# A change to a kernel

A Trainium2 kernel in raw Bass. Each change is traced through the code before it is run; then its result is given, and at the end why.

## The inputs

From the reference program:

~~~python
kernel_name = 'mk_adaln_d2_jaxref_r8_7abfa1'
~~~

The reference program's inputs, by name, type and shape:

~~~text
L0_attn_x: float32 [1, 1024, 256]
L0_attn_Wq: float32 [256, 256]
L0_attn_bq: float32 [256]
L0_attn_Wk: float32 [256, 256]
L0_attn_bk: float32 [256]
L0_attn_Wv: float32 [256, 256]
L0_attn_bv: float32 [256]
L0_attn_Wg: float32 [256, 256]
L0_attn_bg: float32 [256]
L0_attn_Wo: float32 [256, 256]
L0_attn_bo: float32 [256]
L0_ffn_gate_W_packed: int32 [2048, 128]
L0_ffn_gate_scales: float32 [2048, 8]
L0_ffn_up_W_packed: int32 [2048, 128]
L0_ffn_up_scales: float32 [2048, 8]
L0_ffn_down_W_packed: int32 [256, 1024]
L0_ffn_down_scales: float32 [256, 64]
L0_c: float32 [1, 256]
L0_wmod: float32 [256, 1536]
L1_attn_Wq: float32 [256, 256]
L1_attn_bq: float32 [256]
L1_attn_Wk: float32 [256, 256]
L1_attn_bk: float32 [256]
L1_attn_Wv: float32 [256, 256]
L1_attn_bv: float32 [256]
L1_attn_Wo: float32 [256, 256]
L1_attn_bo: float32 [256]
L1_ffn_ln1_w: float32 [256]
L1_ffn_ln2_w: float32 [256]
L1_ffn_Wq: float32 [256, 256]
L1_ffn_Wk: float32 [256, 256]
L1_ffn_Wv: float32 [256, 256]
L1_ffn_Wo: float32 [256, 256]
L1_ffn_A: float32 [256, 16]
L1_ffn_B: float32 [16, 1024]
L1_ffn_W_in_base: float32 [1024, 256]
L1_ffn_W_up_base: float32 [1024, 256]
L1_ffn_W_down: float32 [256, 1024]
L1_c: float32 [1, 256]
L1_wmod: float32 [256, 1536]
~~~

## The kernel

This version passes the check below. Parts that the changes do not touch are left out, as marked.

~~~python
from contextlib import ExitStack
import numpy as np
import concourse.bass as bass
from concourse import mybir
ALU = mybir.AluOpType
ACT = mybir.ActivationFunctionType
AX = mybir.AxisListType.X
F32 = mybir.dt.float32
F32R = mybir.dt.float32r
BF16 = mybir.dt.bfloat16
I32 = mybir.dt.int32
U16 = mybir.dt.uint16
P = 128
T = 1024
D = 256
H = 16
DH = D // H
NT = T // P
KC = D // P
HALF = 512
NH = T // HALF
CHUNK = 64
F0, F1 = 2048, 1024
FC = (F0 // P, F1 // P)
FC_BASE = (0, F0 // P)
R = 16
# ... lines 27 to 40 stand in the diff
def is_diag(c, kt):
    return kt // 4 == c
WT_BANK = (6, 7, 6, 7, 6, 6, 7, 0, 1, 6, 7, 0)
# ... lines 44 to 93 stand in the diff
    ctx = ExitStack()
    with ctx:
        def sb(name, shape, dt=F32):
            return ctx.enter_context(nc.sbuf_tensor(name, shape, dt))
        def sem(name):
            return ctx.enter_context(nc.semaphore(name))
        def overlay(*groups):
            made, most, size = [], 0, {F32: 4, F32R: 4, I32: 4, BF16: 2, U16: 2}
            for group in groups:
                with ExitStack() as e:
                    made.append([e.enter_context(nc.sbuf_tensor(*x)) for x in group])
                most = max(most, sum(int(np.prod(x[1][1:])) * size[x[2]] for x in group))
            sb("hold_" + groups[0][0][0], [P, most // 4], F32)
# ... lines 107 to 121 left out
        (wmod0, raw0), (wmod1,), (parts, vp), (b_hi, m_hi) = overlay(
            [("wmod0", [P, KC, 1536], F32), ("raw0", [P, 5, KC, D], F32)],
            [("wmod1", [P, KC, 1536], F32)],
            [("parts", [P, 2, 3, T], BF16), ("vp", [P, NT, H, 32], F32)],
            [("b_hi", [P, F1], F32R), ("m_hi", [P, T], F32R)])
        raw = sb("raw", [P, 4, KC, D])
        ((packed, wf_hi, wf_lo, wd, nib, sgn, dbl, r16, gl, it, it_hi, it_lo), (_, v1, g, qT, cum, km), (nat,),
         (qr, kr)) = overlay(
            [("packed", [P, 3 * F0], I32), ("wf_hi", [P, 2, 6 * P], F32R), ("wf_lo", [P, 2, 6 * P], F32R),
             ("wd", [P, 2, 6 * P], F32), ("nib", [P, 2, 3 * P], U16), ("sgn", [P, 2, 3 * P], U16),
             ("dbl", [P, 2, 3 * P], BF16), ("r16", [P, 3 * P], U16), ("gl", [P, 2, HALF], F32),
             ("it", [P, 2, HALF], F32), ("it_hi", [P, 2, HALF], F32R), ("it_lo", [P, 2, HALF], F32R)],
# ... lines 134 to 136 left out
            [("qr", [P, H, T], BF16), ("kr", [P, H, T], BF16)])
        (qk,), (pt,), (parts3,) = overlay([("qk", [P, NT, 2 * D], F32)], [("pt", [P, 4, 2, HALF], F32)],
                                          [("parts3", [P, 2, 3, T], BF16)])
        part_sets = [[parts[:, 0], parts[:, 1], other[:, 0], other[:, 1]] for other in (parts2, parts3)]
        t1 = sb("t1", [P, 2, HALF])
        t2 = sb("t2", [P, 2, HALF])
# ... lines 143 to 147 left out
        rope_c = sb("rope_c", [P, 2, NT, DH])
        rope_s = sb("rope_s", [P, 2, NT, DH])
# ... lines 150 to 164 left out
        ident = sb("ident", [P, P])
        identb = sb("identb", [P, P], BF16)
        ones = sb("ones", [P, P])
        bd = sb("bd", [P, VW])
# ... lines 169 to 178 stand in the diff
        a_rep = sb("a_rep", [P, KC, 96])
        a_hi = sb("a_hi", [P, KC, 96], F32R)
        a_lo = sb("a_lo", [P, KC, 96], F32R)
        woa = sb("woa", [P, KC, 96])
        b_raw = sb("b_raw", [P, F1])
        psum = ctx.enter_context(nc.psum_tensor("psum", [P, 8, HALF], F32))
        bank = [psum[:, i, :] for i in range(8)]
        scr = nc.dram_tensor("parts_scratch", [4, P, 3, T], BF16, kind="Internal").ap()
        names = """ld_x ld_vec ld_wmod0 ld_wmod0b ld_raw0 ld_bias ld_rope ld_packed ld_scales ld_wmod1
# ... lines 188 to 195 left out
            qt sp_h sp_r sp_m sp_l pw qr_ld0 qr_ld1 qr_ld2 qr_ld3 vp_e
            p1_s p1_mx m_max m_step m_t m_c m_ld0 m_ld1 s2 ex pv ob ot at_r
# ... lines 198 to 201 left out
        S = {n: sem(n) for n in names}
        block = ctx.enter_context(nc.Block())
        @block.sync
        def _(sp):
            def load(dst, src, s):
                sp.dma_start(dst, src).then_inc(S[s], 16)
# ... lines 208 to 210 left out
            for i, n in enumerate(["L0_c", "L1_c"]):
                load(vrow[2 * i:2 * i + 2, :], a[n].rearrange("o (c p) -> (o c) p", p=P), "ld_vec")
            for i, n in enumerate(["L0_attn_bo", "L1_attn_bv", "L1_attn_bo", "L1_ffn_ln1_w", "L1_ffn_ln2_w"]):
# ... lines 214 to 216 left out
            for i, n in enumerate("qkvgo"):
# ... lines 218 to 238 left out
            for i, n in enumerate("qkvo"):
                load(raw[:, i], a[f"L1_attn_W{n}"].rearrange("(o p) k -> p o k", p=P), "ld_raw1")
            load(a_nat[:, :, :], a["L1_ffn_A"].rearrange("(o p) r -> p o r", p=P), "ld_a")
            sp.wait_ge(S["b_zero"], 1)
            for i in range(3):
                load(b_raw[32 * i:32 * i + R, :], a["L1_ffn_B"], "ld_b")
            sp.wait_ge(S["mod_mm"], 2)
            load(wmod1[:, :, :], a["L1_wmod"].rearrange("(c p) n -> p c n", p=P), "ld_wmod1")
# ... lines 247 to 278 stand in the diff
                         a[f"L1_ffn_{n}"][f * P:(f + 1) * P, :], f"nat{f}")
                load(nat[:, 2 * F0 + f * D:2 * F0 + (f + 1) * D].rearrange("p (o k) -> p o k", o=KC),
                     a["L1_ffn_W_down"][:, f * P:(f + 1) * P].rearrange("(o p) k -> p o k", p=P), f"nat{f}")
            xout = out.rearrange("o (t p) d -> p (o t) d", p=P)
            for v in range(4):
                sp.wait_ge(S["x_upd"], 12 + v + 1)
                sp.dma_start(xout[:, 2 * v:2 * v + 2, :], x[:, 2 * v:2 * v + 2, :]).then_inc(S["out_done"], 16)
            sp.wait_ge(S["out_done"], 64)
        @block.tensor
        def _(pe):
            def mm3(dst, st_hi, st_lo, mv_hi, mv_lo, first, last):
                pe.matmul(dst, st_hi, mv_hi, start=first, stop=False)
                pe.matmul(dst, st_hi, mv_lo, start=False, stop=False)
                return pe.matmul(dst, st_lo, mv_hi, start=False, stop=last)
# ... lines 293 to 301 left out
            def layer_norm(n):
                for u in range(4):
                    half, dt = divmod(u, 2)
# ... lines 305 to 311 left out
            def token_major(t, dst, c0, c1):
                for kc in range(KC):
                    m = mm3(dst, h_hi[:, kc, t * P:(t + 1) * P], h_lo[:, kc, t * P:(t + 1) * P],
                            w_hi[:, kc, c0:c1], w_lo[:, kc, c0:c1], kc == 0, kc == KC - 1)
                return m
            def attention_transposes(k):
                for u in range(4):
                    half, dt = divmod(u, 2)
# ... lines 320 to 324 left out
            def out_projection(k):
                for u in range(4):
                    half, dt = divmod(u, 2)
# ... lines 328 to 526 left out
            for w in range(8):
                dt, is_k, half = w // 4, (w // 2) % 2, w % 2
# ... lines 529 to 531 left out
                for j in range(4):
                    c0 = is_k * D + dt * P
                    m = pe.transpose(bank[w % 4][:, j * P:(j + 1) * P], qk[:, 4 * half + j, c0:c0 + P], ident[:, :])
                m.then_inc(S["qt"], 1)
            def attention(l):
                pe.wait_ge(S["sp_r"], 8 * l + 8)
                pe.wait_ge(S["vp_e"], 8 * l + 8)
                pe.wait_ge(S["kr_ones"], 1)
                pe.wait_ge(S["const_ok"], 1)
                def bank_free(before):
                    if before is None:
# ... lines 543 to 600 stand in the diff
                                          start=kt == 0, stop=kt == 4 * c + 3)
                        m.then_inc(S["pv"], 2)
                    elif what == "out":
                        n = 8 * l + i
                        pe.wait_ge(S["ob"], n + 1)
                        bank_free(at[1])
# ... lines 607 to 613 stand in the diff
            for i in range(2):
                pe.wait_ge(S["at_e"], 4 + i + 1)
                weight(9 + i, raw[:, i])
            out_projection(1)
# ... lines 618 to 642 left out
            for w in range(8):
                dt, is_k, half = w // 4, (w // 2) % 2, w % 2
# ... lines 645 to 647 left out
                tok = slice(half * HALF, (half + 1) * HALF)
                for kc in range(KC):
                    c0 = is_k * D + dt * P
                    m = mm3(bank[w % 4][:, :], w_hi[:, kc, c0:c0 + P], w_lo[:, kc, c0:c0 + P],
                            h_hi[:, kc, tok], h_lo[:, kc, tok], kc == 0, kc == KC - 1)
                m.then_inc(S["qt"], 1)
# ... lines 654 to 681 left out
        def _(act):
# ... lines 683 to 689 left out
            def layer_norm_mod(n):
                l, second = divmod(n, 2)
                act.wait_ge(S["mod_ok"], (1, 2, 3, 3)[n])
                for u in range(4):
                    half, dt = divmod(u, 2)
                    act.wait_ge(S["ln_t"], 4 * n + u + 1)
                    act.activation(hT[:, dt, half * HALF:(half + 1) * HALF], bank[u][:, :], ACT.Identity,
                                   scale=onep[:, l, 6 * second + 2 + dt:6 * second + 3 + dt],
                                   bias=mod[:, l, 6 * second + dt:6 * second + dt + 1]).then_inc(S["ln_f"], 1)
            def attention_out(k):
                for u in range(4):
                    half, dt = divmod(u, 2)
                    act.wait_ge(S["att_t"], 4 * k + u + 1)
                    b, dst = bank[(6, 7, 0, 1)[u]], attT[k][:, dt, half * HALF:(half + 1) * HALF]
                    if k == 1:
                        q = act.activation(dst, b[:, :], ACT.Identity, bias=vec[:, 3, dt:dt + 1])
                    else:
                        q = act.copy(dst, b[:, :])
                    q.then_inc(S["at_e"], 1)
            def projected(k):
                act.wait_ge(S["mod_ok"], k + 2)
                for u in range(4):
                    half, dt = divmod(u, 2)
                    act.wait_ge(S["wo_m"], 4 * k + u + 1)
                    act.activation(y[:, dt, half * HALF:(half + 1) * HALF], bank[2 + u][:, :], ACT.Identity,
                                   scale=gate[:, k, 4 + dt:5 + dt], bias=gbo[:, k, dt:dt + 1]).then_inc(S["ysem"], 1)
            def v_copy(l):
                for t in range(NT):
# ... lines 718 to 720 left out
                    act.copy(vp[:, t, :, 0:DH], bank[5 + 2 * (t % 2)][:, 0:D].rearrange("p (h d) -> p h d", h=H)
                             ).then_inc(S["vp_e"], 1)
            def split(l):
                def middle(w):
                    act.wait_ge(S["sp_r"], 8 * l + w + 1)
                    n, half = divmod(w, 2)
                    act.copy(part_sets[l][n][:, (1, 2)[n % 2], half * HALF:(half + 1) * HALF], rest[:, w % 2, :]
                             ).then_inc(S["sp_m"], 1)
                for w in range(9):
                    if w < 8:
                        n, half = divmod(w, 2)
                        act.wait_ge(S["qt"], 8 * l + w + 1)
                        if l == 1:
                            act.wait_ge(S["pw"], 16 * (n + 1))
                        act.copy(part_sets[l][n][:, (0, 1)[n % 2], half * HALF:(half + 1) * HALF], bank[w % 4][:, :]
# ... lines 736 to 738 left out
            def mlp_operand_hi(u):
                half, dt = divmod(u, 2)
                act.wait_ge(S["h_f"], u + 1)
                act.copy(h_hi[:, dt, half * HALF:(half + 1) * HALF], t2[:, u % 2, :]).then_inc(S["h_hi_s"], 1)
# ... lines 743 to 751 stand in the diff
                        b = 4 + 2 * at[0]
                        act.activation(pt[:, n % 4, :, 0:w], psum[:, b:b + 2, 0:w], ACT.Exp, scale=0.25
                                       ).then_inc(S["ex"], 1)
# ... lines 755 to 770 stand in the diff
            def mlp_weights_hi(f, i):
                n = FC_BASE[f] + i
                if n >= 2:
                    act.wait_ge(S["fdn"], 2 * (n - 1))
                for k, (b, c0, c1) in enumerate([(6, 0, 512), (7, 512, 768)]):
                    act.wait_ge(S["wf_t"], 2 * n + k + 1)
                    act.copy(wf_hi[:, i % 2, c0:c1], bank[b][:, 0:c1 - c0]).then_inc(S["wf_h"], 1)
            def mlp(f, func):
                units = 2 * FC[f]
                for n in range(units + 1):
                    N = 2 * FC_BASE[f] + n
                    if n < units:
# ... lines 783 to 789 left out
                        act.copy(it_hi[:, N % 2, :], it[:, N % 2, :]).then_inc(S["it_h"], 1)
# ... lines 791 to 793 left out
            act.copy(vec[:, :, :], bank[4][:, 0:7 * KC].rearrange("p (i c) -> p i c", c=KC)).then_inc(S["vec_ok"], 1)
# ... lines 795 to 806 left out
            for t in range(NT):
                act.wait_ge(S["q_t"], t + 1)
                act.copy(qT[:, :, t * P:(t + 1) * P], bank[t % 2][:, 0:D].rearrange("p (c k) -> p c k", c=KC)
# ... lines 810 to 820 left out
            for u in range(4):
                half, dt = divmod(u, 2)
# ... lines 823 to 836 left out
            act.copy(woa[:, :, :], bank[1][:, 0:192].rearrange("p (c k) -> p c k", c=KC)).then_inc(S["woa_ok"], 1)
# ... lines 838 to 847 left out
            for half in range(2):
                act.wait_ge(S["rb_m"], half + 1)
                act.copy(rb[:, half * HALF:(half + 1) * HALF], bank[4 + half][:, :]).then_inc(S["rb_ok"], 1)
            for u in range(4):
                half, dt = divmod(u, 2)
                act.wait_ge(S["a_f"], u + 1)
                act.copy(h_hi[:, dt, half * HALF:(half + 1) * HALF], t2[:, u % 2, :]).then_inc(S["a_hi_s"], 1)
# ... lines 855 to 869 left out
        def _(ve_):
            dve = ve_
            def weight_lo(i, n, off):
                dve.wait_ge(S["wt_hi"], i + 1)
                dve.tensor_tensor(w_lo[:, :, off:off + D], bank[WT_BANK[i]][:, :].rearrange("p (c k) -> p c k", c=KC),
                                  w_hi[:, :, off:off + D].bitcast(F32), ALU.subtract).then_inc(S["wt_lo"], 1)
# ... lines 876 to 885 left out
            def layer_norm(n):
# ... lines 887 to 891 left out
                for t in range(NT):
                    dve.tensor_scalar(xn[:, t, :], x[:, t, :], mv[:, t, 0:1], rs[:, t:t + 1],
                                      ALU.subtract, ALU.mult).then_inc(S["ln_xn"], 1)
            def halves(n):
                for u in range(5):
# ... lines 897 to 901 left out
                    if u >= 1:
# ... lines 903 to 905 left out
                        dve.tensor_tensor(h_lo[:, dt, tok], hT[:, dt, tok], h_hi[:, dt, tok].bitcast(F32),
                                          ALU.subtract).then_inc(S["ln_hl"], 1)
# ... lines 908 to 914 left out
            def modulation_rest(l):
# ... lines 916 to 919 left out
                dve.tensor_scalar(gtmp[:, 1, l, :], mod[:, l, :], -1.0, None, ALU.mult).then_inc(S["mod_1"], 1)
# ... lines 921 to 958 left out
            def split(l):
                for w in range(9):
                    if w < 8:
                        n, half = divmod(w, 2)
# ... lines 963 to 965 left out
                        dve.tensor_tensor(rest[:, w % 2, :], bank[w % 4][:, :],
                                          part_sets[l][n][:, (0, 1)[n % 2], half * HALF:(half + 1) * HALF], ALU.subtract
                                          ).then_inc(S["sp_r"], 1)
                    if w >= 1:
                        n, half = divmod(w - 1, 2)
                        tok = slice(half * HALF, (half + 1) * HALF)
                        dve.wait_ge(S["sp_m"], 8 * l + w)
                        dve.tensor_tensor(part_sets[l][n][:, (2, 0)[n % 2], tok], rest[:, (w - 1) % 2, :],
                                          part_sets[l][n][:, (1, 2)[n % 2], tok], ALU.subtract).then_inc(S["sp_l"], 1)
            def scaled_product(u, w, f_sem, ok_sem, ok_base):
                half, dt = divmod(u, 2)
                tok = slice(half * HALF, (half + 1) * HALF)
# ... lines 978 to 980 left out
                dve.scalar_tensor_tensor(t2[:, u % 2, :], hT[:, dt, tok], vec[:, w, dt:dt + 1], rb[:, tok],
                                         ALU.mult, ALU.mult).then_inc(S[f_sem], 1)
            def scaled_low(u, hi_sem, ok_sem):
                half, dt = divmod(u, 2)
                tok = slice(half * HALF, (half + 1) * HALF)
                dve.wait_ge(S[hi_sem], u + 1)
                dve.tensor_tensor(h_lo[:, dt, tok], t2[:, u % 2, :], h_hi[:, dt, tok].bitcast(F32),
                                  ALU.subtract).then_inc(S[ok_sem], 1)
            def low_rank_halves():
# ... lines 990 to 992 left out
                dve.tensor_tensor(a_lo[:, :, :], a_rep[:, :, :], a_hi[:, :, :].bitcast(F32), ALU.subtract
                                  ).then_inc(S["ab"], 1)
                dve.wait_ge(S["ld_b"], 48)
                dve.wait_ge(S["pw"], 16 * 8)
                dve.tensor_copy(b_hi[0:96, :], b_raw[0:96, :]).then_inc(S["bst"], 1)
                dve.wait_ge(S["bst"], 1)
                dve.tensor_tensor(b_hi[32:64, :], b_raw[32:64, :], b_hi[32:64, :].bitcast(F32), ALU.subtract
                                  ).then_inc(S["bst"], 1)
            def mlp_operands(k):
# ... lines 1002 to 1004 left out
                elif k <= 8 and k % 2 == 1:
                    scaled_product(k // 2, 6, "h_f", "h_ok", 0)
                elif k <= 8:
                    scaled_low(k // 2 - 1, "h_hi_s", "h_ok")
# ... lines 1009 to 1030 stand in the diff
                            dve.wait_ge(S["att_w"], 8 + n)
                        b = bank[at[0]][:, :].rearrange("p (t h d) -> p t h d", t=4, h=4)
                        dve.reciprocal(rd[:, :, :], b[:, :, :, DH]).then_inc(S["at_r"], 1)
                        dve.wait_ge(S["at_r"], n + 1)
                        dve.tensor_tensor(att[:, 4 * c:4 * c + 4, 4 * gp * DH:4 * (gp + 1) * DH].rearrange(
                            "p t (h d) -> p t h d", h=4), b[:, :, :, 0:DH],
                            rd[:, :, :].unsqueeze(3).to_broadcast([P, 4, 4, DH]), ALU.mult).then_inc(S["att_w"], 1)
            def dequantise_bits(i):
# ... lines 1039 to 1047 left out
                for k, s in enumerate((6, 2)):
                    dve.tensor_scalar(nib[:, k, :], r16[:, :], s, 0x1C0, ALU.logical_shift_left, ALU.bitwise_and)
                for k, s in enumerate((12, 8)):
# ... lines 1051 to 1053 left out
            def dequantise_value(i):
# ... lines 1055 to 1057 left out
                dve.tensor_scalar(dbl[:, :, :], nib[:, :, :].bitcast(BF16), 2.0, -0.25, ALU.mult, ALU.add
# ... lines 1059 to 1065 left out
            def mlp_weights_lo(f, i):
# ... lines 1067 to 1069 left out
                for k, (b, c0, c1) in enumerate([(6, 0, 512), (7, 512, 768)]):
                    dve.wait_ge(S["wf_h"], 2 * n + k + 1)
                    dve.tensor_tensor(wf_lo[:, i % 2, c0:c1], bank[b][:, 0:c1 - c0],
                                      wf_hi[:, i % 2, c0:c1].bitcast(F32), ALU.subtract).then_inc(S["wf_l"], 1)
            def mlp(f):
                units = 2 * FC[f]
                for n in range(units):
# ... lines 1077 to 1079 left out
                    if N >= 2:
                        dve.wait_ge(S["it_l"], N - 1)
                    dve.tensor_tensor(it[:, N % 2, :], bank[5][:, :], gl[:, N % 2, :], ALU.mult).then_inc(S["it_s"], 1)
                    if n % 2 == 0 and n // 2 + 1 < FC[f]:
# ... lines 1084 to 1090 stand in the diff
            layer_norm(0)
            modulation_first()
            for i in range(4):
# ... lines 1094 to 1129 left out
            def normalise(t):
                dve.wait_ge(S["cr"], t + 1)
                b = bank[4 + t % 2][:, 0:2 * VW].rearrange("p (f e) -> p f e", f=2)
                dve.tensor_tensor(att[:, t, :].rearrange("p (f h d) -> p f h d", f=2, h=8),
                                  b[:, :, 0:P].rearrange("p f (h d) -> p f h d", h=8),
                                  rc[:, 1, :, :].unsqueeze(3).to_broadcast([P, 2, 8, DH]), ALU.mult
# ... lines 1136 to 1138 left out
            for c in range(16):
# ... lines 1140 to 1144 left out
                dst = cum[:, 0, :, :] if c == 0 else km[:, c % 2, :, :]
# ... lines 1146 to 1164 left out
            dve.tensor_scalar(scales[:, :, :, :], scales[:, :, :, :], 4.0, None, ALU.mult).then_inc(S["s4"], 1)
# ... lines 1166 to 1200 left out
            dve.tensor_scalar(ve[:, :], ss[:, :], 1.0 / D, 1e-6, ALU.mult, ALU.add).then_inc(S["ss_ve"], 1)
# ... lines 1202 to 1215 left out
            for half in range(2):
                dve.wait_ge(S["ha_m"], half + 1)
                dve.wait_ge(S["z_ok"], half + 1)
                dve.scalar_tensor_tensor(t2[0:96, half, :], t1[0:96, half, :], 0.1, bank[half][0:96, :],
                                         ALU.mult, ALU.mult).then_inc(S["mm_f"], 1)
# ... lines 1221 to 1234 left out
        def _(pool):
# ... lines 1236 to 1238 left out
            pool.memset(tri[:, :], 0.0).then_inc(S["idz"], 1)
# ... lines 1240 to 1243 left out
            pool.tensor_scalar(identb[:, :], ident[:, :], 1.0, None, ALU.mult).then_inc(S["ident_ok"], 1)
            blocks = bd[:, 0:P].rearrange("p (h d) -> p h d", d=DH)
            pool.affine_select(out=blocks, in_=blocks, compare_op=ALU.is_ge, fill=0.0, base=0,
                               pattern=[[-DH, 8], [0, DH]], channel_multiplier=1).then_inc(S["idz"], 1)
            pool.affine_select(out=bd[:, P:VW], in_=bd[:, P:VW], compare_op=ALU.is_ge, fill=0.0, base=0,
                               pattern=[[-DH, 8]], channel_multiplier=1).then_inc(S["idz"], 1)
# ... lines 1250 to 1254 left out
            pool.affine_select(out=bd[:, P:VW], in_=bd[:, P:VW], compare_op=ALU.is_ge, fill=0.0, base=DH - 1,
                               pattern=[[DH, 8]], channel_multiplier=-1).then_inc(S["const_ok"], 1)
            pool.memset(b_raw[0:96, :], 0.0).then_inc(S["b_zero"], 1)
            pool.memset(a_rep[:, :, :], 0.0).then_inc(S["a_rep_ok"], 1)
            def rope_sin(l, t):
# ... lines 1260 to 1262 left out
                for i in range(2):
                    if l == 0:
                        v = [z.rearrange("p (h j two) -> p h two j", h=2 * H, two=2) for z in (t2[:, t % 2, :], qk[:, t, :])]
                        s = rope_s[:, l, t, :].rearrange("p (j two) -> p two j", two=2)[:, i, :]
                    else:
                        v = [z.rearrange("p (h two j) -> p h two j", h=2 * H, two=2) for z in (t2[:, t % 2, :], qk[:, t, :])]
                        s = rope_s[:, l, t, :].rearrange("p (two j) -> p two j", two=2)[:, i, :]
                    q = pool.tensor_tensor(v[0][:, :, i, :], v[1][:, :, 1 - i, :],
                                           s.unsqueeze(1).to_broadcast([P, 2 * H, DH // 2]), ALU.mult)
# ... lines 1272 to 1277 left out
            for i in range(3):
                q = pool.tensor_scalar(a_rep[:, :, 32 * i:32 * i + R], a_nat[:, :, :], 1.0, None, ALU.mult)
            q.then_inc(S["a_rep_ok"], 1)
            pool.wait_ge(S["sg"], 1)
            for t in range(NT):
                pool.wait_ge(S["ca"], t + 1)
                pool.tensor_tensor(att[:, t, :], att[:, t, :], g[:, t, :], ALU.mult).then_inc(S["att_w"], 1)
            def mlp(f):
                def scale(i):
# ... lines 1287 to 1289 left out
                    for m in range(3):
                        src = nib[:, :, m * P:(m + 1) * P].bitcast(BF16).rearrange("p n (b j) -> p b j n", b=8)
                        q = pool.tensor_tensor(
                            wd[:, i % 2, m * D:(m + 1) * D].rearrange("p (b j n) -> p b j n", b=8, n=2), src,
                            scales[:, m, i, :].unsqueeze(2).unsqueeze(3).to_broadcast([P, 8, 16, 2]), ALU.mult)
# ... lines 1295 to 1301 left out
                for n in range(2 * FC[f]):
# ... lines 1303 to 1306 left out
                    pool.tensor_tensor(it_lo[:, N % 2, :], it[:, N % 2, :], it_hi[:, N % 2, :].bitcast(F32),
                                       ALU.subtract).then_inc(S["it_l"], 1)
# ... lines 1309 to 1312 left out
            for t in range(NT):
                rope_sin(1, t)
            pool.wait_ge(S["rp_t2"], 16)
            pool.memset(kr[PARTS_ROWS:PARTS_ROWS + 3, :, :].bitcast(F32),
# ... lines 1317 to 1338 stand in the diff
def rope_tables():
    f = np.float32
    cos, sin = np.zeros((2, T, DH), f), np.zeros((2, T, DH), f)
    inv = (f(1.0) / np.power(f(10000.0), np.arange(0, DH, 2, dtype=f) / f(DH))).astype(f)
# ... lines 1343 to 1345 left out
    theta = np.power(f(10000.0), f(-2.0) * np.arange(DH // 2, dtype=f) / f(DH)).astype(f)
# ... lines 1347 to 1372 left out
~~~

## The check

Each version is built for the chip and then run in the instruction-level simulator with its race detector on. The run must end, and the outputs must be finite and agree with the reference within bounds. A version can fail by a data race, a semaphore race, a deadlock, NaN or inf, wrong values, a read of memory that it has not written, or a refusal by the build. The simulator fills memory that was never written with NaN and refuses most reads of bytes that still belong to an earlier tile.

## Change 1, to the kernel above

~~~diff
--- before.py
+++ after.py
@@ -27,14 +27,24 @@
 VW = P + 8
 PARTS_ROWS = 96
 NEG = -1.0e30
-P1 = [(qt, ch) for qt in range(NT) for ch in range(qt // 4 + 1)]
-P2 = [(c, kt) for c in range(NH) for kt in range(4 * c + 4)]
+BLOCKS = [(0, 0), (0, 1), (1, 0), (1, 1), (2, 0), (2, 1), (3, 1), (3, 0)]
 GROUPS = H // 4
-P1_AHEAD = 56
-SPARE = GROUPS * len(P2) - 12
-ROWMAX_LAG = 6
-def p1_width(qt, ch):
-    return min(HALF, (qt + 1) * P - ch * HALF)
+def p1_banks():
+    banks = []
+    for blk, (g, c) in enumerate(BLOCKS):
+        for ch in range(c + 1):
+            for qt in range(4 * c, 4 * c + 4):
+                w = min(HALF, (qt + 1) * P - ch * HALF)
+                k = HALF // w
+                for h0 in range(0, 4, k):
+                    banks.append((blk, g, c, qt, ch, w, h0, k))
+    return banks
+BANKS = p1_banks()
+BANKS_END = [max(i for i, x in enumerate(BANKS) if x[0] == blk) + 1 for blk in range(len(BLOCKS))]
+STEPS = [(blk, g, c, kt) for blk, (g, c) in enumerate(BLOCKS) for kt in range(4 * c + 4)]
+STEPS_END = [max(i for i, x in enumerate(STEPS) if x[0] == blk) + 1 for blk in range(len(BLOCKS))]
+FULL = [blk for blk, (g, c) in enumerate(BLOCKS) if c == 1]
+SPARE = len(STEPS) - 12
 def p2_cols(c, kt):
     q0 = max(kt * P, c * HALF)
     return q0, (c + 1) * HALF - q0
@@ -44,50 +54,104 @@
 KV_BANK = (2, 3, 6)
 RING = 3
 def attention_order():
-    order, done, used = [], 0, 0
-    holder = [None] * RING
-    total = H * len(P1)
-    def in_ring(what, i):
-        nonlocal used
+    hop = 200.0
+    order, used = [], 0
+    holder, freed = [None] * RING, [0.0] * RING
+    pe = dve = act = 0.0
+    banks = scores = values = 0
+    maxima, outs = [], []
+    loaded = [None] * len(BLOCKS)
+    ex = {}
+    pair_free = [0.0, 0.0]
+    value_end = []
+    copied = 0.0
+    def in_ring(what, i, cost):
+        nonlocal used, pe
         b = used % RING
+        pe = max(pe, freed[b]) + cost
         order.append((what, i, b, holder[b]))
         holder[b] = (what, i)
         used += 1
-    def chunks(n):
-        nonlocal done
-        for _ in range(n):
-            if done < total:
-                in_ring("max", done)
-                done += 1
-                if done % len(P1) == ROWMAX_LAG and done > len(P1):
-                    in_ring("rowmax", done // len(P1) - 1)
-                if done == total:
-                    in_ring("rowmax", H - 1)
-    chunks(P1_AHEAD)
-    steps = GROUPS * len(P2)
-    pending = []
-    for i in range(steps + 1):
-        if i < steps:
-            order.append(("score", i, 0))
-        chunks(1)
-        if i < steps:
-            order.append(("score", i, 1))
-        chunks(1)
-        chunks(1)
-        if i >= 1:
-            order.append(("value", i - 1))
-        chunks(1)
-        for b in pending:
-            in_ring("out", b)
-        pending = []
-        if i >= 1:
-            g, s = divmod(i - 1, len(P2))
-            c, kt = P2[s]
-            if kt == 4 * c + 3:
-                order.append(("copy", 2 * g + c))
-                pending = [2 * g + c]
-    for b in pending:
-        in_ring("out", b)
+        return b
+    def ready_score():
+        if scores == 2 * len(STEPS):
+            return None
+        i, half = divmod(scores, 2)
+        blk = STEPS[i][0]
+        if loaded[blk] is None:
+            return None
+        t = max(pair_free[half], loaded[blk])
+        if i >= 2:
+            if values < i - 1:
+                return None
+            t = max(t, value_end[i - 2])
+        return t
+    def ready_value():
+        if values == len(STEPS) or (values, 1) not in ex:
+            return None
+        blk, _, c, kt = STEPS[values]
+        return max(ex[(values, 1)] + hop, copied if kt == 0 else 0.0)
+    while values < len(STEPS) or maxima or outs:
+        choice = []
+        ring = freed[used % RING]
+        if maxima:
+            choice.append((max(maxima[0][0], ring), 0, "rowmax"))
+        if outs:
+            choice.append((max(outs[0][0], ring), 1, "out"))
+        if banks < len(BANKS):
+            choice.append((ring, 2, "max"))
+        t = ready_value()
+        if t is not None:
+            choice.append((t, 3, "value"))
+        t = ready_score()
+        if t is not None:
+            choice.append((t, 4, "score"))
+        now = [x for x in choice if x[0] <= pe]
+        t, _, what = min(now, key=lambda x: x[1]) if now else min(choice)
+        pe = max(pe, t)
+        if what == "max":
+            blk, g, c, qt, ch, w, h0, k = BANKS[banks]
+            b = in_ring("max", banks, k * (w / 2.4 + 14 + 58 * (ch == qt // 4)))
+            dve = max(dve, pe + hop) + 157 + 1.04 * k * w
+            freed[b] = dve + hop
+            banks += 1
+            if banks == BANKS_END[blk]:
+                if c == 1:
+                    dve += 250
+                maxima.append((dve + 1700, blk))
+        elif what == "rowmax":
+            blk = maxima.pop(0)[1]
+            b = in_ring("rowmax", blk, 80)
+            act = max(act, pe + hop) + 255
+            freed[b] = act + hop
+            loaded[blk] = act + 3300
+        elif what == "out":
+            blk = outs.pop(0)[1]
+            b = in_ring("out", blk, 520)
+            dve = max(dve, pe + hop) + 700
+            freed[b] = dve + hop
+        elif what == "score":
+            i, half = divmod(scores, 2)
+            blk, g, c, kt = STEPS[i]
+            w = p2_cols(c, kt)[1]
+            pe += 2 * (w / 2.4 + 14 + 58 * is_diag(c, kt))
+            order.append(("score", i, half))
+            act = max(act, pe + hop) + 160 + 1.7 * w
+            ex[(i, half)] = act
+            pair_free[half] = act + hop
+            scores += 1
+        else:
+            blk, g, c, kt = STEPS[values]
+            w = p2_cols(c, kt)[1]
+            pe += 4 * w / 2.4 + 130
+            order.append(("value", values))
+            value_end.append(pe)
+            values += 1
+            if values == STEPS_END[blk]:
+                order.append(("copy", blk))
+                act = max(act, pe + hop) + 590
+                copied = act + hop
+                outs.append((copied, blk))
     return order
 ORDER = attention_order()
 def build(nc, a, out):
@@ -169,10 +233,10 @@
         minus1 = sb("minus1", [P, 1])
         tri = sb("tri", [P, P], BF16)
         rc = sb("rc", [P, 2, 2, 8])
-        mx = sb("mx", [P, 2, NT, 2])
-        m8 = sb("m8", [P, 2, NT])
-        mr = sb("mr", [P, NT])
-        m3 = sb("m3", [P, 2, 3, NT], BF16)
+        mx = sb("mx", [P, 2, 4, 4, 2])
+        m16 = sb("m16", [P, 2, 4, 4])
+        mr = sb("mr", [P, 4, 4])
+        m3 = sb("m3", [P, 2, 4, 3, 4], BF16)
         m3T = sb("m3T", [P, 2, P], BF16)
         rd = sb("rd", [P, 4, 4])
         a_nat = sb("a_nat", [P, KC, R])
@@ -247,32 +311,40 @@
             sp.wait_ge(S["wt_t"], 9)
             for i, n in enumerate("qkvo"):
                 load(raw[:, i], a[f"L1_ffn_W{n}"].rearrange("(o p) k -> p o k", p=P), "ld_raw2")
-            def spread(l, dt):
+            def parts_out(l, dt):
                 for is_k in range(2):
                     w2 = 2 * dt + is_k
                     sp.wait_ge(S["sp_l"], 2 * (4 * l + w2 + 1))
                     sp.dma_start(scr[w2], part_sets[l][w2][:, :, :]).then_inc(S["pw"], 16)
-                for four in range(2):
-                    for is_k, (dst, order) in enumerate([(qr, (0, 1, 0, 1, 0, 2)), (kr, (1, 1, 2, 2, 0, 1))]):
-                        w2 = 2 * dt + is_k
-                        if four == 0:
-                            sp.wait_ge(S["pw"], 16 * (4 * l + 2 * dt + 2))
-                        for slot, part in enumerate(order):
-                            sp.dma_start(dst[DH * slot:DH * (slot + 1), 8 * dt + 4 * four:8 * dt + 4 * four + 4, :],
-                                         scr[w2, 4 * DH * four:4 * DH * (four + 1), part, :].rearrange(
-                                             "(h d) t -> d h t", d=DH)).then_inc(S[f"qr_ld{2 * dt + four}"], 16)
-            def row_max(l, h):
-                n = H * l + h
+            def spread(l, gp):
+                dt, four = divmod(gp, 2)
+                if four == 0:
+                    sp.wait_ge(S["pw"], 16 * (4 * l + 2 * dt + 2))
+                for is_k, (dst, order) in enumerate([(qr, (0, 1, 0, 1, 0, 2)), (kr, (1, 1, 2, 2, 0, 1))]):
+                    for slot, part in enumerate(order):
+                        sp.dma_start(dst[DH * slot:DH * (slot + 1), 4 * gp:4 * gp + 4, :],
+                                     scr[2 * dt + is_k, 4 * DH * four:4 * DH * (four + 1), part, :].rearrange(
+                                         "(h d) t -> d h t", d=DH)).then_inc(S[f"qr_ld{gp}"], 16)
+            def row_max(l, blk):
+                n = len(BLOCKS) * l + blk
+                g, c = BLOCKS[blk]
                 sp.wait_ge(S["m_c"], n + 1)
-                sp.dma_start(qr[PARTS_ROWS:PARTS_ROWS + 3, h, :], m3T[0:3 * NT, h % 2, :]
-                             ).then_inc(S[f"m_ld{h % 2}"], 16)
+                for j in range(4):
+                    sp.dma_start(qr[PARTS_ROWS:PARTS_ROWS + 3, 4 * g + j, c * HALF:(c + 1) * HALF],
+                                 m3T[12 * j:12 * j + 12, n % 2, :]).then_inc(S[f"m_ld{n % 2}"], 16)
             for l in range(2):
-                for dt in range(2):
-                    spread(l, dt)
-                for h in range(H):
-                    row_max(l, h)
-            sp.wait_ge(S["s2"], 2 * 2 * GROUPS * len(P2))
-            sp.wait_ge(S["p1_s"], 2 * H * len(P1))
+                parts_out(l, 0)
+                spread(l, 0)
+                spread(l, 1)
+                parts_out(l, 1)
+                row_max(l, 0)
+                spread(l, 2)
+                row_max(l, 1)
+                spread(l, 3)
+                for blk in range(2, len(BLOCKS)):
+                    row_max(l, blk)
+            sp.wait_ge(S["s2"], 2 * 2 * len(STEPS))
+            sp.wait_ge(S["p1_s"], 2 * len(BANKS))
             for f in range(FC[1]):
                 for m, n in enumerate(["W_in_base", "W_up_base"]):
                     load(nat[:, m * F0 + f * D:m * F0 + (f + 1) * D],
@@ -543,58 +615,59 @@
                         return
                     what, i = before
                     if what == "max":
-                        pe.wait_ge(S["p1_mx"], H * len(P1) * l + i + 1)
+                        pe.wait_ge(S["p1_mx"], len(BANKS) * l + i + 1)
                     elif what == "rowmax":
-                        pe.wait_ge(S["m_c"], H * l + i + 1)
+                        pe.wait_ge(S["m_c"], len(BLOCKS) * l + i + 1)
                     else:
                         pe.wait_ge(S["att_w"], 8 * (l + 1) + i + 1)
+                groups = []
                 for what, i, *at in ORDER:
                     if what == "max":
-                        n = H * len(P1) * l + i
-                        h, (qt, ch) = i // len(P1), P1[i % len(P1)]
-                        w = p1_width(qt, ch)
+                        blk, g, c, qt, ch, w, h0, k = BANKS[i]
+                        if g not in groups:
+                            groups.append(g)
+                            pe.wait_ge(S[f"qr_ld{g}"], 16 * 12 * (l + 1))
+                        bank_free(at[1])
                         diag = ch == qt // 4
-                        if i % (4 * len(P1)) == 0:
-                            pe.wait_ge(S[f"qr_ld{h // 4}"], 16 * 12 * (l + 1))
-                        bank_free(at[1])
-                        b = bank[at[0]]
-                        m = pe.matmul(b[:, 0:w], qr[0:PARTS_ROWS, h, qt * P:(qt + 1) * P],
-                                      kr[0:PARTS_ROWS, h, ch * HALF:ch * HALF + w], start=True, stop=not diag)
-                        if diag:
-                            m = pe.matmul(b[:, w - P:w], identb[:, :], tri[:, :], start=False, stop=True)
+                        for j in range(k):
+                            h = 4 * g + h0 + j
+                            b = bank[at[0]][:, j * w:(j + 1) * w]
+                            m = pe.matmul(b, qr[0:PARTS_ROWS, h, qt * P:(qt + 1) * P],
+                                          kr[0:PARTS_ROWS, h, ch * HALF:ch * HALF + w], start=True, stop=not diag)
+                            if diag:
+                                m = pe.matmul(b[:, w - P:w], identb[:, :], tri[:, :], start=False, stop=True)
                         m.then_inc(S["p1_s"], 1)
                     elif what == "rowmax":
-                        n = H * l + i
+                        n = len(BLOCKS) * l + i
                         pe.wait_ge(S["m_step"], 4 * n + 4)
                         bank_free(at[1])
-                        pe.transpose(bank[at[0]][:, :].bitcast(BF16)[0:3 * NT, 0:P],
-                                     m3[:, i % 2, :, :].rearrange("p a b -> p (a b)"), identb[:, :]
+                        pe.transpose(bank[at[0]][:, :].bitcast(BF16)[0:48, 0:P],
+                                     m3[:, n % 2, :, :, :].rearrange("p a b c -> p (a b c)"), identb[:, :]
                                      ).then_inc(S["m_t"], 1)
                     elif what == "score":
-                        gp, s = divmod(i, len(P2))
-                        n = 2 * (GROUPS * len(P2) * l + i) + at[0]
-                        q0, w = p2_cols(*P2[s])
-                        kt = P2[s][1]
+                        blk, gp, c, kt = STEPS[i]
+                        n = 2 * (len(STEPS) * l + i) + at[0]
+                        q0, w = p2_cols(c, kt)
+                        if kt == 0 and at[0] == 0:
+                            nb = len(BLOCKS) * l + blk
+                            pe.wait_ge(S[f"m_ld{nb % 2}"], 64 * (nb // 2 + 1))
+                        if i >= 1:
+                            pe.wait_ge(S["ex"], n - 1)
                         for j in range(2):
                             h = 4 * gp + 2 * at[0] + j
-                            if s == 0:
-                                pe.wait_ge(S[f"m_ld{h % 2}"], 16 * (8 * l + h // 2 + 1))
-                            if j == 0 and 2 * i + at[0] >= 2:
-                                pe.wait_ge(S["ex"], n - 1)
                             m = pe.matmul(bank[4 + 2 * at[0] + j][:, 0:w], kr[0:PARTS_ROWS + 3, h, kt * P:(kt + 1) * P],
-                                          qr[0:PARTS_ROWS + 3, h, q0:q0 + w], start=True, stop=not is_diag(*P2[s]))
-                            if is_diag(*P2[s]):
+                                          qr[0:PARTS_ROWS + 3, h, q0:q0 + w], start=True, stop=not is_diag(c, kt))
+                            if is_diag(c, kt):
                                 m = pe.matmul(bank[4 + 2 * at[0] + j][:, 0:P], tri[:, :], identb[:, :],
                                               start=False, stop=True)
                         m.then_inc(S["s2"], 1)
                     elif what == "value":
-                        gp, s = divmod(i, len(P2))
-                        n = 2 * (GROUPS * len(P2) * l + i)
-                        c, kt = P2[s]
+                        blk, gp, c, kt = STEPS[i]
+                        n = 2 * (len(STEPS) * l + i)
                         q0, w = p2_cols(c, kt)
                         pe.wait_ge(S["ex"], n + 2)
-                        if kt == 0 and 8 * l + 2 * gp + c:
-                            pe.wait_ge(S["ob"], 8 * l + 2 * gp + c)
+                        if kt == 0 and 8 * l + blk:
+                            pe.wait_ge(S["ob"], 8 * l + blk)
                         for j in range(4):
                             m = pe.matmul(bank[3][32 * j:32 * j + 32, q0 - c * HALF:q0 - c * HALF + w],
                                           vp[:, kt, 4 * gp + j, :], pt[:, (n + j // 2) % 4, j % 2, 0:w],
@@ -607,7 +680,7 @@
                         for j in range(4):
                             m = pe.transpose(bank[at[0]][:, j * P:(j + 1) * P], osb[:, n % 2, j * P:(j + 1) * P], ident[:, :])
                         m.then_inc(S["ot"], 1)
-                pe.wait_ge(S["p1_mx"], H * len(P1) * (l + 1))
+                pe.wait_ge(S["p1_mx"], len(BANKS) * (l + 1))
             attention(0)
             attention_transposes(1)
             pe.wait_ge(S["ld_raw2"], 64)
@@ -743,9 +816,9 @@
             def attention(l):
                 for what, i, *at in ORDER:
                     if what == "score":
-                        gp, s = divmod(i, len(P2))
-                        n = 2 * (GROUPS * len(P2) * l + i) + at[0]
-                        w = p2_cols(*P2[s])[1]
+                        blk, gp, c, kt = STEPS[i]
+                        n = 2 * (len(STEPS) * l + i) + at[0]
+                        w = p2_cols(c, kt)[1]
                         act.wait_ge(S["s2"], n + 1)
                         if n >= 4:
                             act.wait_ge(S["pv"], n - 3)
@@ -755,16 +828,15 @@
                         if l == 1 and at[0] == 1 and i - SPARE in (1, 3, 5, 7):
                             mlp_operand_hi((i - SPARE) // 2)
                     elif what == "rowmax":
-                        n = H * l + i
+                        n = len(BLOCKS) * l + i
                         act.wait_ge(S["m_t"], n + 1)
                         if n >= 2:
-                            act.wait_ge(S[f"m_ld{i % 2}"], 16 * (n // 2))
-                        act.copy(m3T[0:3 * NT, i % 2, :], bank[at[0]][:, :].bitcast(BF16)[0:3 * NT, 0:P]
+                            act.wait_ge(S[f"m_ld{n % 2}"], 64 * (n // 2))
+                        act.copy(m3T[0:48, n % 2, :], bank[at[0]][:, :].bitcast(BF16)[0:48, 0:P]
                                  ).then_inc(S["m_c"], 1)
                     elif what == "copy":
                         n = 8 * l + i
-                        gp, c = divmod(i, 2)
-                        act.wait_ge(S["pv"], 2 * (GROUPS * len(P2) * l + gp * len(P2) + (4 if c == 0 else 12)))
+                        act.wait_ge(S["pv"], 2 * (len(STEPS) * l + STEPS_END[i]))
                         if n >= 2:
                             act.wait_ge(S["ot"], n - 1)
                         act.copy(osb[:, n % 2, :], bank[3][:, :]).then_inc(S["ob"], 1)
@@ -1009,22 +1081,23 @@
             def attention(l):
                 for what, i, *at in ORDER:
                     if what == "max":
-                        n = H * len(P1) * l + i
-                        h, (qt, ch) = i // len(P1), P1[i % len(P1)]
+                        n = len(BANKS) * l + i
+                        blk, g, c, qt, ch, w, h0, k = BANKS[i]
+                        nb = len(BLOCKS) * l + blk
                         dve.wait_ge(S["p1_s"], n + 1)
-                        if i % len(P1) == 0 and H * l + h >= 2:
-                            dve.wait_ge(S["m_max"], H * l + h - 1)
-                        dve.tensor_reduce(mx[:, h % 2, qt, ch:ch + 1], bank[at[0]][:, 0:p1_width(qt, ch)], AX, ALU.max
+                        if i == (BANKS_END[blk - 1] if blk else 0) and nb >= 2:
+                            dve.wait_ge(S["m_step"], 4 * (nb - 1))
+                        dst = mx[:, nb % 2, h0:h0 + k, qt - 4, ch] if c else m16[:, nb % 2, h0:h0 + k, qt]
+                        dve.tensor_reduce(dst, bank[at[0]][:, 0:k * w].rearrange("p (k w) -> p k w", k=k), AX, ALU.max
                                           ).then_inc(S["p1_mx"], 1)
-                        if i % len(P1) == len(P1) - 1:
+                        if c and i == BANKS_END[blk] - 1:
                             dve.wait_ge(S["p1_mx"], n + 1)
-                            if H * l + h >= 2:
-                                dve.wait_ge(S["m_step"], 4 * (H * l + h - 1))
-                            dve.tensor_reduce(m8[:, h % 2, :], mx[:, h % 2, :, :], AX, ALU.max).then_inc(S["m_max"], 1)
+                            dve.tensor_reduce(m16[:, nb % 2, :, :], mx[:, nb % 2, :, :, :], AX, ALU.max
+                                              ).then_inc(S["m_max"], 1)
                     elif what == "score" and l == 1 and at[0] == 0 and i >= SPARE:
                         mlp_operands(i - SPARE)
                     elif what == "out":
-                        gp, c = divmod(i, 2)
+                        gp, c = BLOCKS[i]
                         n = 8 * l + i
                         dve.wait_ge(S["ot"], n + 1)
                         if n:
@@ -1084,7 +1157,6 @@
                         mlp_weights_lo(f, n // 2 + 1)
                     if f == 0 and n // 2 + 2 < FC[f]:
                         (dequantise_bits, dequantise_value)[n % 2](n // 2 + 2)
-            dve.memset(mx[:, :, :, :], -3.0e38)
             dve.memset(ones[:, :], 1.0)
             for t0 in range(0, NT, 2):
                 layer_norm_stats(0, t0)
@@ -1317,22 +1389,24 @@
                         float(np.array([0xBF80BF80], np.uint32).view(np.float32)[0])).then_inc(S["kr_ones"], 1)
             pool.wait_ge(S["kr_ones"], 1)
             def attention(l):
-                for what, i, *at in ORDER:
-                    if what == "max" and i % len(P1) == len(P1) - 1:
-                        h = i // len(P1)
-                        n = H * l + h
-                        b = h % 2
-                        pool.wait_ge(S["m_max"], n + 1)
-                        if n >= 2:
-                            pool.wait_ge(S["m_t"], n - 1)
-                        pool.tensor_scalar(m3[:, b, 0, :], m8[:, b, :], 1.0, None, ALU.mult).then_inc(S["m_step"], 1)
-                        pool.wait_ge(S["m_step"], 4 * n + 1)
-                        pool.tensor_tensor(mr[:, :], m8[:, b, :], m3[:, b, 0, :], ALU.subtract).then_inc(S["m_step"], 1)
-                        pool.wait_ge(S["m_step"], 4 * n + 2)
-                        pool.tensor_scalar(m3[:, b, 1, :], mr[:, :], 1.0, None, ALU.mult).then_inc(S["m_step"], 1)
-                        pool.wait_ge(S["m_step"], 4 * n + 3)
-                        pool.tensor_tensor(m3[:, b, 2, :], mr[:, :], m3[:, b, 1, :], ALU.subtract
-                                           ).then_inc(S["m_step"], 1)
+                for blk, (g, c) in enumerate(BLOCKS):
+                    n = len(BLOCKS) * l + blk
+                    b = n % 2
+                    if c:
+                        pool.wait_ge(S["m_max"], len(FULL) * l + FULL.index(blk) + 1)
+                    else:
+                        pool.wait_ge(S["p1_mx"], len(BANKS) * l + BANKS_END[blk])
+                    if n >= 2:
+                        pool.wait_ge(S["m_t"], n - 1)
+                    m = m16[:, b, :, :]
+                    pool.tensor_scalar(m3[:, b, :, 0, :], m, 1.0, None, ALU.mult).then_inc(S["m_step"], 1)
+                    pool.wait_ge(S["m_step"], 4 * n + 1)
+                    pool.tensor_tensor(mr[:, :, :], m, m3[:, b, :, 0, :], ALU.subtract).then_inc(S["m_step"], 1)
+                    pool.wait_ge(S["m_step"], 4 * n + 2)
+                    pool.tensor_scalar(m3[:, b, :, 1, :], mr[:, :, :], 1.0, None, ALU.mult).then_inc(S["m_step"], 1)
+                    pool.wait_ge(S["m_step"], 4 * n + 3)
+                    pool.tensor_tensor(m3[:, b, :, 2, :], mr[:, :, :], m3[:, b, :, 1, :], ALU.subtract
+                                       ).then_inc(S["m_step"], 1)
             attention(0)
             attention(1)
             mlp(1)
~~~

### Trace

1. Hunks in order.
- Hunk 1: P1 and P2 become BLOCKS, BANKS and STEPS.
- Hunk 2: `attention_order` becomes a small timing model that fills ORDER.
- Hunk 3: `mx`, `m16`, `mr` and `m3` get new shapes.
- Hunk 4: the sync queue splits `spread` into `parts_out` and `spread(l, gp)`. `row_max` sends four DMAs per block, and these are interleaved with the spreads. Touches qr, kr, scr, m3T, pw, qr_ld*, m_ld*.
- Hunks 5 and 6: PE packs several heads into one ring bank (0 to 2) and has new waits on qr_ld, m_ld and ex.
- Hunk 7: ACT indices for exp, rowmax and copy.
- Hunks 8 and 9: DVE maxima per bank; the memset of `mx` goes.
- Hunk 10: Pool splits the maxima per block.

2. Sizes. A c=0 block has w = 128, 256, 384, 512 and k = 4, 2, 1, 1, so 1+2+4+4 = 11 banks. A c=1 block has 16+11 = 27. BANKS_END is 11, 38, 49, 76, 87, 114, 141, 152. STEPS_END is 4, 12, 16, 24, 28, 36, 44, 48. SPARE is 48-12 = 36, as before (4*12-12).

3. Do the heads packed in one bank destroy one another? With w=128, head j does start=True, then its diagonal add, then head j+1 starts. The PSUM page of the Trainium skill says a start clears bits over the whole bank but not data. Head j has already finished its add, so its values stay. Sound.

4. Is every byte of `mx` written without the memset? For c=1, `mx[:, nb % 2, h0:h0 + k, qt - 4, ch]` covers qt 4..7 and ch 0, 1 for all four heads, before `m16` is reduced from it. For c=0, `m16[..., qt]` is written directly for qt 0..3. All covered. The output [P,k] matches the input [P,k,w] reduced on X.

5. Reuse of `m16`, `mx` and `m3`. At a block's first bank DVE waits `m_step` >= 4*(nb-1). For nb=2 that is 4, the end of block 0, which has the same parity. Pool waits `m_t` >= n-1 before rewriting m3. `mr` of block n is written after `m_step` 4n+1, which includes block n-1's last step. Pool's first wait is `m_max` 4*l+index+1 for c=1, or `p1_mx` for c=0; both name the right producer.

6. Layout: m3 flattens to 12*head + 4*part + qt, 48 rows. `m3T[12 * j:12 * j + 12]` against three rows of 512 gives part, then qt*128+token. Both hold 1536 elements in the same order, so the values land where the score reads them.

7. Does `m_ld` admit a partial count? Four DMAs give 64. PE waits 64*(nb//2+1), and ACT waits 64*(n//2) before it refills the same m3T slot. So the next set of the same parity starts only after the full count. For n=2 the wait is 64, for n=15 it is 448. No ambiguity.

8. Can the queue order deadlock? SP issues spread(l,2) only after row_max(l,0), which waits `m_c`. PE's first wait on qr_ld2 comes at bank 76. Rowmax 0 becomes ready about 1700 ns after bank 10, and a 512-wide bank costs the model about 690 ns on DVE, so it is placed a few banks later, near bank 14. Rowmax 1 falls near bank 41, before bank 114, where group 3 begins. No cycle.

9. ORDER on the other engines. Score i requires value i-2 emitted, so ACT's `pv` >= n-3 refers to earlier work. Values need their exps emitted; `copy` follows the last value of its block; outs pop in block order, so `att_w` 8*(l+1)+i+1 still names the right one. The `ex` wait n-1 for i >= 1 is the old condition 2*i+at >= 2.

10. What did the old sync order guarantee that the new one drops? Old: spread(l,0) and spread(l,1) both came before any row_max, and spread(l,1) contained `sp.wait_ge(S["pw"], 16 * (4 * l + 2 * dt + 2))` with dt=1. So every row_max, and every score that waits on it, followed completion of all four `sp.dma_start(scr[w2], part_sets[l][w2]...)`. New: `parts_out(l, 1)`, then `row_max(l, 0)`, and only then `spread(l, 2)`, which holds the wait pw >= 16*(4l+4).

11. Does someone overwrite the source of those two DMAs? part_sets[1] is parts[:,0], parts[:,1], parts3[:,0], parts3[:,1]. The overlay `(qk,), (pt,), (parts3,)` puts parts3 at the same address as `pt`. parts3 is 2*3*1024*2 = 12288 bytes, with w2=2 at bytes 0..6143 and w2=3 at 6144..12287. `pt` is 4 slots of 2*512*4 = 4096 bytes. The first four exps of layer 1 (n = 96 to 99, slots 0 to 3, w=512 at the start) write slots 0, 1 and 2 over exactly these bytes.

12. What orders those exps after the DMA reads? For l=1, the exp waits `s2`, and `pv` for the slot. The score waits `m_ld0` 64*(8//2+1) = 320, filled by row_max(1,0). That DMA waits `m_c` 9, from the rowmax transpose, from `m_step`, from the maxima of group 0, whose matmuls wait qr_ld0 384. qr_ld0 comes from spread(1,0), which waits pw >= 16*6 = 96, the parts of w2 = 0 and 1 only. The pw increments of w2 = 2, 3 (to 128) are not on this chain.

13. Other possible closers. ACT's `act.wait_ge(S["pw"], 16 * (n + 1))` in split reaches only 64. `pw` 16*8 in `low_rank_halves` is a DVE wait; `mlp_operands` runs from step 36 on. PE's wait on qr_ld2, which would carry pw 128, comes at bank 76, while score 0 is ready about 3.5 us after rowmax 0, some twenty banks in. PE's waits on entering attention are sp_r, vp_e, kr_ones and const_ok, none of them pw.

14. Does the shared SP queue order them? The DMA page of the Trainium skill says completion is not FIFO per issuing engine, so a later DMA's full count says nothing about an earlier one. row_max(1,0) completing therefore does not prove that parts_out(1,1) has read parts3. In layer 0 the second half lies in parts2, not in the `pt` overlay, so the conflict belongs to layer 1.

15. Other places: the final SP waits, s2 192 and p1_s 304, still cover all qr and kr reads before `nat` is loaded over qr.

16. Forecast: build, values, semaphores and progress look sound. The fault is the unordered pair in layer 1: the DMA read of parts3 by `parts_out(1, 1)` and ACT's Exp write to `pt`. In time the DMA probably finishes first, so values may well be right, but no semaphore orders the two and a race detector should report it.

Verdict before the run: it fails with a data race (chance of passing: 12 in 100).

### Result

The version failed with a data race.

~~~text
RaceCondition: Single-core race (core 0)
WRITE(pt) without proper synchronization with prior op READ(parts3) that updates pw to 112, but this WRITE only waited on pw >= 96. The prior op is SDMA packets on HWDGE queue of SP (qSPDynamicHW) engines 0,1,2,3,4,5,6,7,8,9,10,11,12,13,14,15 (#153 on engine 0).
Prior Instruction I-227 :  SP DMACopy wait:S[sp_l]>=14 out=[dt.bfloat16@parts_scratch_set+786432:[[3072, 128], [1, 3072]]] in=[dt.bfloat16@parts3_set:[[6144, 128], [1, 3072]]] queue=qSPDynamicHW mode=Copy oob_is_err=True cce_op=AluOpType.bypass single_packet=False ant_dge_precooked=True  update:S[pw]+=16
Current Instruction I-5899 : ACT Activation wait:S[pv]>=93 out=[dt.float32@pt_set:[[4096, 128], [1, 1024]]] in=[dt.float32@psum_set+2048:[[4096, 128], [1, 1024]], 0, 0.25, 0] func=ActivationFunctionType.Exp  update:S[ex]++1
~~~

## Trying a fix

Steps 10 to 12 found this fault. I-227 reads `parts3` for w2=2 and raises `pw` to 112; I-5899 is ACT's Exp into `pt`, which knew only `pw` >= 96. The `pw` wait moved behind `row_max(l, 0)`. Restoring it before that call also covers w2=3, with `pw` at 128.

~~~diff
--- before.py
+++ after.py
@@ -338,4 +338,5 @@
                 spread(l, 1)
                 parts_out(l, 1)
+                sp.wait_ge(S["pw"], 16 * (4 * l + 4))
                 row_max(l, 0)
                 spread(l, 2)
~~~

In layer 1, SP sees `pw` >= 128 before it issues `row_max(1, 0)`. Score 0 waits on `m_ld0` from those DMAs, and the Exp waits on `s2`, so every write of `pt` follows both reads of `parts3`. The count is exact: four stores per layer, 16 each. They are already issued and need nothing from a row maximum, so no cycle arises. The remaining risk is a second fault later in layer 1 that the first one hid. Chance of passing: 85 in 100.

The patched version passed the check.

The pass confirms that the added wait closes the reported race and that the queues still make progress; the patched version was not run on a chip. The patch cures the fault. It gives up the overlap of `row_max(l, 0)` with the last stores, in layer 0 too, where `parts3` is not in use, and makes the `pw` wait in `spread(l, 2)` redundant. PE's first score of layer 1 could carry the wait instead; that variant was not run.

## Why change 1 failed

`pt` and `parts3` are members of one `overlay`, so they share bytes, and a write of one must be ordered after the earlier DMA reads of the other. In the passing kernel both `spread` calls of a layer came before any `row_max`, so the wait for all the layer's stores stood ahead of every score.

The shared queue does not help. Within one ring a later packet's write does follow an earlier packet's read, but nothing is ordered across engines. The message puts the store on sixteen engines. By the rule on the Trainium skill's DMA page, the number of engines divides the slowest dimension of both sides, so each DMA of `row_max`, with 12 source and 3 destination partitions, runs on at most three. A chip has the same unordered overwrite and could send wrong parts to `scr`; whether timing ever exposes it is not run.

The trace in hindsight. The forecast was right, by the real cause. Steps 10 to 12 decided it.

Step 11 is false where it says the exps "write slots 0, 1 and 2 over exactly these bytes": n = 98 belongs to kt = 1 with w = 384, so it writes 3072 of the 4096 bytes of slot 2. Step 14 is too strong where it says that a later DMA's full count "says nothing about an earlier one": on a ring that both use, the later write follows the earlier read. Its conclusion holds, because the store also runs on engines that the later DMA does not use. Step 1 miscounts the hunks, which does not touch the forecast: the diff has eleven, of which 7 and 8 are ACT's, 9 and 10 DVE's, and 11 Pool's.

Step 13 placed the `low_rank_halves` wait by way of left-out lines; the message, which credits the write only with `pw` >= 96, settles that doubt. Step 8's bank positions for rowmax are estimates from the timing model. The message does not name the pair with w2 = 3, which the same chain leaves open for the exps that reach its bytes; the wait in the patched version covers it as well.

To carry over. When DMA issues on a queue are reordered, list each wait that moves later and check which buffers relied on it, overlaid ones included, even for engines that never name that semaphore.
